# Cross-attention, then a gated feed-forward network, with layer norms and residuals

A Trainium2 kernel in raw Bass, and a series of changes to it. Each change is traced through the code, then its result is given.

The kernel handles 8192 rows as 16 tiles of 512. A first pass runs attention for tile 0 while the scalar engine rounds eleven weight pieces to float32r and the vector engine counts the elements that rounding altered; that count selects resident rounded weights or float32 chunks streamed through `ring`. Each later pass but the last, which has no attention steps, interleaves the feed-forward steps of tile `f` with the attention steps of tile `a = f + 1`, and every engine walks the same step list and emits its own part. Attention products use the four PSUM banks `ab`, feed-forward products the four banks `fb`, and activations are split into a rounded part and a remainder. Cross-engine order comes only from counted semaphores.

## The inputs

The reference program's inputs, by name, type and shape:

~~~text
x: float32 [32, 256, 256]
ctx_1024: float32 [32, 77, 256]
L0_xattn_Wq: float32 [256, 256]
L0_xattn_bq: float32 [256]
L0_xattn_Wk: float32 [256, 256]
L0_xattn_bk: float32 [256]
L0_xattn_Wv: float32 [256, 256]
L0_xattn_bv: float32 [256]
L0_xattn_Wo: float32 [256, 256]
L0_xattn_bo: float32 [256]
L0_ffn_w1_w: float32 [1024, 256]
L0_ffn_w1_s: float32 [1024]
L0_ffn_w2_w: float32 [1024, 256]
L0_ffn_w2_s: float32 [1024]
L0_ffn_h1_w: float32 [1024, 1024]
L0_ffn_h1_s: float32 [1024]
L0_ffn_h2_w: float32 [1024, 1024]
L0_ffn_h2_s: float32 [1024]
L0_ffn_w3_w: float32 [256, 1024]
L0_ffn_w3_s: float32 [256]
~~~

## The kernel

This version passes the check below.

~~~python
from contextlib import ExitStack
import concourse.bass as bass
from concourse import mybir
F32 = mybir.dt.float32
F32R = mybir.dt.float32r
I32 = mybir.dt.int32
ALU = mybir.AluOpType
ACT = mybir.ActivationFunctionType
AX_X = mybir.AxisListType.X
P = 128
B, TQ, TK, D = 32, 256, 77, 256
H = 8
HD = D // H
HID = 1024
TILE = 512
NB = TILE // TQ
NT = B // NB
NQ = TILE // P
KD = D // P
KH = HID // P
HG = H // 4
G2 = 2 * TK
G4 = 4 * TK
def column_of(head):
    g, r, second = head // 4, head % 4 // 2, head % 2
    return 4 * r + 2 * g + second
SCALE = float(HD) ** -0.5
EPS = 1e-5
MASKED = -3.0e38
CHUNK = 2048
STAGES = 7
ORDER = [
    ("L1", 0), ("T1", 0), ("L1", 1), ("KV", 0), ("L1", 2), ("Q", 0), ("L1", 3), ("S", 0),
    ("L1", 4), ("S", 1), ("L1", 5), ("S", 2), ("L1", 6), ("L1", 7), ("L1E", 0), ("S", 3),
    ("EXP", 0), ("EXP", 1), ("EXP", 2), ("EXP", 3),
    ("L2", 0), ("L2", 1), ("L2", 2), ("PT", 0), ("L2", 3), ("PT", 1), ("L2", 4), ("PV", 0),
    ("PT", 2), ("L2", 5), ("PT", 3), ("L2", 6), ("PV", 1), ("SEED", 0), ("L2", 7),
    ("L3", 0), ("O", 0), ("L3", 1), ("L3", 2), ("LN2S", 0), ("L3", 3), ("L3", 4), ("LN2A", 0),
    ("L3", 5), ("LN1S", 0), ("L3", 6), ("L3", 7), ("T2", 0), ("CTX", 0), ("L4", 0), ("LN1A", 0),
    ("L4", 1),
]
FFN = ("L1", "L1E", "L2", "L3", "L4")
NEXT = ("LN1S", "LN1A", "CTX")
def steps(ffn, att, nxt):
    return [(s, n) for s, n in ORDER if (ffn if s in FFN else nxt if s in NEXT else att)]
FIRST = [
    ("KV", 0), ("T1", 0), ("ROUND", 0), ("Q", 0), ("CHECK", 0), ("ROUND", 1), ("CHECK", 1), ("ROUND", 2),
    ("S", 0), ("S", 1), ("S", 2), ("S", 3), ("EXP", 0), ("ROUND", 3), ("EXP", 1), ("EXP", 2),
    ("EXP", 3), ("ROUND", 4), ("ROUND", 5), ("CHECK", 2), ("PT", 0), ("PT", 1), ("CHECK", 3), ("PV", 0),
    ("ROUND", 6), ("PT", 2), ("CHECK", 4), ("PT", 3), ("CHECK", 5), ("PV", 1), ("SEED", 0), ("ROUND", 7),
    ("CHECK", 6), ("CHECK", 7), ("O", 0), ("ROUND", 8), ("ROUND", 9), ("LN2S", 0), ("CHECK", 8), ("LN2A", 0),
    ("ROUND", 10), ("CHECK", 9), ("CHECK", 10), ("COUNT", 0), ("T2", 0), ("LN1S", 0), ("LN1A", 0), ("CTX", 0),
]
def build_kernel(nc, x, ctx_t, w_att, vectors, w1, w2, h1, h2, w3, out):
    x_tiles = x.rearrange("(t j p) d -> t p j d", j=NQ, p=P)
    out_tiles = out.rearrange("(t j p) d -> t p j d", j=NQ, p=P)
    ctx_tiles = ctx_t.rearrange("t p k c -> t p (k c)")
    with ExitStack() as es:
        def sem(name):
            return es.enter_context(nc.semaphore(name))
        slab_bytes = 211936
        es.enter_context(nc.sbuf_tensor("slab", [P, slab_bytes // 4], F32))
        base = nc.sbuf_base - slab_bytes
        top = [base]
        def put(name, shape, dt=F32, at=None):
            n = 4
            for s in shape[1:]:
                n *= s
            if at is None:
                at = top[0]
                top[0] += (n + 31) // 32 * 32
                assert top[0] <= base + slab_bytes, (name, top[0] - base)
            return nc.alloc_sbuf_tensor_at(name, shape, dt, offset=at), at
        w1_sb, _ = put("w1_sb", [P, KD, HID], F32R)
        w2_sb, _ = put("w2_sb", [P, KD, HID], F32R)
        h1_sb, _ = put("h1_sb", [P, KH, HID], F32R)
        h2_sb, _ = put("h2_sb", [P, KH, HID], F32R)
        w3_sb, _ = put("w3_sb", [P, KH, D], F32R)
        a_hi, a_hi_at = put("a_hi", [P, KH, TILE], F32R)
        a_lo, a_lo_at = put("a_lo", [P, KH, TILE], F32R)
        b_hi, b_hi_at = put("b_hi", [P, KH, TILE], F32R)
        b_lo, b_lo_at = put("b_lo", [P, KH, TILE], F32R)
        a_f32, _ = put("a_f32", [P, KH, TILE], at=a_lo_at)
        b_f32, _ = put("b_f32", [P, KH, TILE], at=b_lo_at)
        ln1_t, _ = put("ln1_t", [P, KD, TILE], at=b_lo_at)
        q_t, _ = put("q_t", [P, HG, TILE], at=b_lo_at + 4096)
        ctx_sb, _ = put("ctx_sb", [P, KD, NB * TK], at=b_lo_at + 8192)
        stage = [put(f"stage{i}", [P, CHUNK], at=[a_hi_at, a_lo_at, b_hi_at][i // 2] + 8192 * (i % 2))[0]
                 for i in range(STAGES - 1)]
        ln2_hi, ln2_at = put("ln2_hi", [P, KD, TILE], F32R)
        ln2_lo, _ = put("ln2_lo", [P, KD, TILE], F32R)
        attn_t, _ = put("attn_t", [TK, H, TQ], at=ln2_at)
        w_att_sb, _ = put("w_att_sb", [P, 4, KD, D])
        wq_sb, wk_sb, wv_sb, wo_sb = (w_att_sb[:, i] for i in range(4))
        x_in, _ = put("x_in", [P, NQ, D])
        xln, _ = put("xln", [P, NQ, D])
        x1_keep, keep_at = put("x1_keep", [P, NQ, D])
        out_sb, _ = put("out_sb", [P, NQ, D])
        stage.append(put("stage6", [P, CHUNK], at=keep_at)[0])
        k_diag, _ = put("k_diag", [P, HG, NB, G2])
        v_sb, _ = put("v_sb", [TK, NB, D])
        probs, probs_at = put("probs", [P, NQ, H * TK])
        heads_t, _ = put("heads_t", [P, KD, TILE], at=probs_at)
        x1, _ = put("x1", [P, NQ, D], at=probs_at + 2 * H * TK * 4)
        ring = [put(f"ring{i}", [P, P])[0] for i in range(2)]
        id32, _ = put("id32", [P, P])
        mask, _ = put("mask", [P, TK])
        n_small = 4 * KH + 2 * KD
        vec, _ = put("vec", [P, n_small + 3 * D])
        s1_sb, s2_sb, h1s_sb, h2s_sb = (vec[:, KH * i:KH * (i + 1)] for i in range(4))
        bq_sb, bk_sb = (vec[:, 4 * KH + KD * i:4 * KH + KD * (i + 1)] for i in range(2))
        bo_sb, bv_sb, s3_sb = (vec[:, n_small + D * i:n_small + D * (i + 1)] for i in range(3))
        mx, _ = put("mx", [P, NQ, H])
        total, _ = put("total", [P, NQ, H])
        rtotal, _ = put("rtotal", [P, NQ, H])
        st = [put(f"st{i}", [P, NQ, 6])[0] for i in range(2)]
        mv = [put(f"mv{i}", [P, NQ, 2])[0] for i in range(2)]
        veps = [put(f"veps{i}", [P, NQ])[0] for i in range(2)]
        rstd = [put(f"rstd{i}", [P, NQ])[0] for i in range(2)]
        spare, _ = put("spare", [P, 1])
        eps, _ = put("eps", [P, NQ])
        minus_half, _ = put("minus_half", [P, NQ])
        inexact, _ = put("inexact", [P, 11])
        inexact_row, _ = put("inexact_row", [P, 1])
        ones, _ = put("ones", [P, 1])
        flag, _ = put("flag", [1, 1], I32)
        fb = es.enter_context(nc.psum_tensor("ffn_banks", [P, 4, 512], F32))
        ab = es.enter_context(nc.psum_tensor("att_banks", [P, 4, 512], F32))
        x_loaded, ctx_loaded, stored = sem("x_loaded"), sem("ctx_loaded"), sem("stored")
        att_w_loaded, vec_loaded = sem("att_w_loaded"), sem("vec_loaded")
        staged = [sem(f"staged{i}") for i in range(STAGES)]
        ring_loaded = [sem("ring_loaded0"), sem("ring_loaded1")]
        ring_used = sem("ring_used")
        const_set, id_ready, kdiag_zero = sem("const_set"), sem("id_ready"), sem("kdiag_zero")
        dve_consts = sem("dve_consts")
        rounded, checked, row_summed = sem("rounded"), sem("checked"), sem("row_summed")
        flag_summed, flag_ready = sem("flag_summed"), sem("flag_ready")
        ln_stats = [sem("ln1_stats"), sem("ln2_stats")]
        ln_mv = [sem("ln1_mv"), sem("ln2_mv")]
        ln_veps = [sem("ln1_veps"), sem("ln2_veps")]
        ln_rstd = [sem("ln1_rstd"), sem("ln2_rstd")]
        ln_ready = [sem("ln1_ready"), sem("ln2_ready")]
        t1_ready, ln1t_done, k_ready, v_ready = sem("t1_ready"), sem("ln1t_done"), sem("k_ready"), sem("v_ready")
        k_done, v_done, q_ready, q_done = sem("k_done"), sem("v_done"), sem("q_ready"), sem("q_done")
        masked, s_ready, max_done, shifted, exp_done = sem("masked"), sem("s_ready"), sem("max_done"), sem("shifted"), sem("exp_done")
        sum_done, rsum_done, probs_ready = sem("sum_done"), sem("rsum_done"), sem("probs_ready")
        pt_ready, pt_act_done, pt_dve_done = sem("pt_ready"), sem("pt_act_done"), sem("pt_dve_done")
        pv_ready, heads_done, o_ready = sem("pv_ready"), sem("heads_done"), sem("o_ready")
        x1_seeded, x1_done, x1_kept = sem("x1_seeded"), sem("x1_done"), sem("x1_kept")
        t2_ready, ln2hi_done, ln2t_done = sem("t2_ready"), sem("ln2hi_done"), sem("ln2t_done")
        gate_ready, up_ready, silu_done, up_used = sem("gate_ready"), sem("up_ready"), sem("silu_done"), sem("up_used")
        h1_hi_done, h1_done = sem("h1_hi_done"), sem("h1_done")
        l2_ready, gelu2_done, h2_done = sem("l2_ready"), sem("gelu2_done"), sem("h2_done")
        l3_ready, gelu3_done, h3_done = sem("l3_ready"), sem("gelu3_done"), sem("h3_done")
        l4_ready, out_scaled, out_ready = sem("l4_ready"), sem("out_scaled"), sem("out_ready")
        pieces = []
        for dram, kept, cols in ((w1, w1_sb, HID), (w2, w2_sb, HID), (h1, h1_sb, HID), (h2, h2_sb, HID), (w3, w3_sb, D)):
            k_piece = CHUNK // cols
            for k in range(0, dram.shape[1], k_piece):
                pieces.append((dram[:, k:k + k_piece].rearrange("p k n -> p (k n)"),
                               kept[:, k:k + k_piece].rearrange("p k n -> p (k n)")))
        NP = len(pieces)
        def general_chunks(step, n):
            if step == "L1":
                return [w[:, k, n * P:(n + 1) * P] for w in (w1, w2) for k in range(KD)]
            if step in ("L2", "L3"):
                w = h1 if step == "L2" else h2
                return [w[:, k, n * P:(n + 1) * P] for k in range(KH)]
            if step == "L4":
                return [w3[:, k, c * P:(c + 1) * P] for _ in range(2) for c in range(KD) for k in range(KH)]
            return []
        CHUNKS = sum(len(general_chunks(s, n)) for s, n in ORDER if s in FFN)
        chunk_base = {}
        at = 0
        for s, n in ORDER:
            if s in FFN:
                chunk_base[s, n] = at
                at += len(general_chunks(s, n))
        block = es.enter_context(nc.Block())
        def whole_program(eng, one_pass):
            with eng.Fori(0, NT - 2) as f:
                one_pass(f, f + 1, True)
            one_pass(NT - 2, NT - 1, False)
            one_pass(NT - 1, None, False)
        @block.sync
        def _(sp):
            def load_x(t):
                src = x_tiles[t] if isinstance(t, int) else x_tiles[bass.ds(t, 1)].rearrange("a p j d -> (a p) j d")
                sp.dma_start(x_in[:], src).then_inc(x_loaded, 16)
            def load_ctx(t):
                src = ctx_tiles[t] if isinstance(t, int) else ctx_tiles[bass.ds(t, 1)].rearrange("a p c -> (a p) c")
                sp.dma_start(ctx_sb[:].rearrange("p k c -> p (k c)"), src).then_inc(ctx_loaded, 16)
            def load_piece(c):
                if c >= STAGES:
                    sp.wait_ge(checked, c - STAGES + 1)
                sp.dma_start(stage[c % STAGES][:], pieces[c][0]).then_inc(staged[c % STAGES], 16)
            def one_pass(f, a, nxt, general):
                for step, n in steps(True, a is not None, nxt) if f is not None else FIRST:
                    if step in FFN and general:
                        for i, src in enumerate(general_chunks(step, n)):
                            c = chunk_base[step, n] + i
                            sp.wait_ge(ring_used, CHUNKS * f + c + 1)
                            sp.dma_start(ring[c % 2][:], src).then_inc(ring_loaded[c % 2], 16)
                    if step == "CHECK" and n + STAGES < NP:
                        load_piece(n + STAGES)
                    if step == "SEED" and nxt:
                        sp.wait_ge(x1_seeded, a + 1)
                        load_x(a + 1)
                    if step == "CTX":
                        if f is None:
                            sp.wait_ge(v_ready, a + 1)
                        else:
                            sp.wait_ge(l3_ready, KH * f + KH)
                        load_ctx(a + 1)
                    if step == "L4" and n == 1:
                        sp.wait_ge(out_ready, 2 * f + 4)
                        dst = out_tiles[f] if isinstance(f, int) else out_tiles[bass.ds(f, 1)].rearrange("a p j d -> (a p) j d")
                        sp.dma_start(dst, out_sb[:]).then_inc(stored, 16)
            load_x(0)
            load_ctx(0)
            sp.dma_start(w_att_sb[:], w_att).then_inc(att_w_loaded, 16)
            sp.dma_start(vec[:], vectors).then_inc(vec_loaded, 16)
            for c in range(STAGES):
                load_piece(c)
            one_pass(None, 0, True, False)
            sp.wait_ge(flag_ready, 1)
            count = sp.value_load(flag[0:1, 0:1], min_val=0, max_val=1 << 23)
            with sp.If(count > 0):
                whole_program(sp, lambda f, a, nxt: one_pass(f, a, nxt, True))
            with sp.Else():
                whole_program(sp, lambda f, a, nxt: one_pass(f, a, nxt, False))
            sp.wait_ge(stored, 16 * (NT + 1))
        @block.tensor
        def _(pe):
            def product(psum, w_sb, rows, hi, lo, ready, base_n, w_is_moving=False):
                for k in range(rows):
                    if ready is not None:
                        pe.wait_ge(ready, base_n + k + 1)
                    for part, x_ap in enumerate((hi(k), lo(k))):
                        left, right = (x_ap, w_sb(k)) if w_is_moving else (w_sb(k), x_ap)
                        mm = nc.tensor.matmul(psum, left, right, start=(k == 0 and part == 0),
                                              stop=(k == rows - 1 and part == 1))
                return mm
            def product_general(psum, c, f, rows, hi, lo, ready, base_n, w_is_moving=False):
                for k in range(rows):
                    if ready is not None:
                        pe.wait_ge(ready, base_n + k + 1)
                    pe.wait_ge(ring_loaded[(c + k) % 2], (16 * (CHUNKS // 2)) * f + 16 * ((c + k) // 2 + 1))
                    for part, x_ap in enumerate((hi(k).bitcast(F32), lo(k).bitcast(F32))):
                        w_ap = ring[(c + k) % 2][:]
                        left, right = (x_ap, w_ap) if w_is_moving else (w_ap, x_ap)
                        mm = nc.tensor.matmul(psum, left, right, start=(k == 0 and part == 0),
                                              stop=(k == rows - 1 and part == 1))
                    mm.then_inc(ring_used, 1)
                return mm
            def signal(sem_, general):
                if general:
                    nc.tensor.drain().then_inc(sem_, 1)
            def one_pass(f, a, nxt, general):
                for step, n in steps(True, a is not None, nxt) if f is not None else FIRST:
                    c0 = chunk_base.get((step, n))
                    if step == "L1":
                        if n == 0:
                            pe.wait_ge(ln2t_done, f + 1)
                        if n == 1:
                            pe.wait_ge(out_scaled, 2 * f + 2)
                        for i, (w_sb, used, ready) in enumerate(((w1_sb, silu_done, gate_ready), (w2_sb, up_used, up_ready))):
                            if n >= 2:
                                pe.wait_ge(used, KH * f + n - 1)
                            bank = fb[:, 2 * (n % 2) + i, :]
                            hi, lo = (lambda k: ln2_hi[:, k, :]), (lambda k: ln2_lo[:, k, :])
                            if general:
                                product_general(bank, c0 + KD * i, f, KD, hi, lo, None, 0)
                                signal(ready, general)
                            else:
                                product(bank, lambda k: w_sb[:, k, n * P:(n + 1) * P], KD, hi, lo, None, 0).then_inc(ready, 1)
                    if step in ("L2", "L3"):
                        w_sb, src_hi, src_lo, h_done, ready, own = (
                            (h1_sb, a_hi, a_lo, h1_done, l2_ready, gelu2_done) if step == "L2"
                            else (h2_sb, b_hi, b_lo, h2_done, l3_ready, gelu3_done))
                        if n == 0 and step == "L2":
                            pe.wait_ge(silu_done, KH * f + KH - 1)
                        if n == 0 and step == "L3":
                            pe.wait_ge(gelu2_done, KH * f + KH - 3)
                        if n >= 4:
                            pe.wait_ge(own, KH * f + n - 3)
                        hi, lo = (lambda k: src_hi[:, k, :]), (lambda k: src_lo[:, k, :])
                        wait_h = h_done if n == 0 else None
                        bank = fb[:, n % 4, :]
                        if general:
                            product_general(bank, c0, f, KH, hi, lo, wait_h, KH * f)
                            signal(ready, general)
                        else:
                            product(bank, lambda k: w_sb[:, k, n * P:(n + 1) * P], KH, hi, lo, wait_h, KH * f).then_inc(ready, 1)
                    if step == "L4":
                        if n == 0:
                            pe.wait_ge(gelu3_done, KH * f + KH - 1)
                        for i in range(2):
                            j = 2 * n + i
                            hi, lo = (lambda k: a_hi[:, k, j * P:(j + 1) * P]), (lambda k: a_lo[:, k, j * P:(j + 1) * P])
                            wait_h = h3_done if j == 0 else None
                            if general:
                                for h in range(KD):
                                    product_general(fb[:, 2 + n, i * D + h * P:i * D + (h + 1) * P], c0 + (KD * i + h) * KH,
                                                    f, KH, hi, lo, wait_h if h == 0 else None, KH * f, w_is_moving=True)
                            else:
                                mm = product(fb[:, 2 + n, i * D:(i + 1) * D], lambda k: w3_sb[:, k, :], KH, hi, lo,
                                             wait_h, KH * f, w_is_moving=True)
                        if general:
                            signal(l4_ready, general)
                        else:
                            mm.then_inc(l4_ready, 1)
                    if step == "T1":
                        pe.wait_ge(ln_ready[0], a + 1)
                        for k in range(KD):
                            for j in range(NQ):
                                mm = nc.tensor.transpose(ab[:, k, j * P:(j + 1) * P], xln[:, j, k * P:(k + 1) * P], id32[:])
                        mm.then_inc(t1_ready, 1)
                    if step == "KV":
                        pe.wait_ge(ctx_loaded, 16 * (a + 1))
                        for m in range(HG):
                            for k in range(KD):
                                mm = nc.tensor.matmul(ab[:, 2, m * NB * TK:(m + 1) * NB * TK], wk_sb[:, k, m * P:(m + 1) * P],
                                                      ctx_sb[:, k, :], start=(k == 0), stop=(k == KD - 1))
                        mm.then_inc(k_ready, 1)
                        for b in range(NB):
                            for k in range(KD):
                                mm = nc.tensor.matmul(ab[0:TK, 3, b * D:(b + 1) * D], ctx_sb[:, k, b * TK:(b + 1) * TK],
                                                      wv_sb[:, k, :], start=(k == 0), stop=(k == KD - 1))
                        mm.then_inc(v_ready, 1)
                    if step == "Q":
                        pe.wait_ge(ln1t_done, a + 1)
                        for m in range(HG):
                            for k in range(KD):
                                mm = nc.tensor.matmul(ab[:, m, :], wq_sb[:, k, m * P:(m + 1) * P], ln1_t[:, k, :],
                                                      start=(k == 0), stop=(k == KD - 1))
                        mm.then_inc(q_ready, 1)
                    if step == "S":
                        if n == 0:
                            pe.wait_ge(q_done, a + 1)
                            pe.wait_ge(k_done, a + 1)
                            pe.wait_ge(v_done, a + 1)
                        if n >= 2:
                            pe.wait_ge(shifted, NQ * a + n - 1)
                        pair = 2 if n % 2 == 0 else 0
                        for g in range(HG):
                            for r in range(2):
                                rows = slice(64 * r, 64 * (r + 1))
                                mm = nc.tensor.matmul(ab[:, pair + r, g * G2:(g + 1) * G2], q_t[rows, g, n * P:(n + 1) * P],
                                                      k_diag[rows, g, n // (TQ // P), :], start=True, stop=True)
                        mm.then_inc(s_ready, 1)
                    if step == "PT":
                        pe.wait_ge(probs_ready, NQ * a + n + 1)
                        if n < 2:
                            pe.wait_ge(shifted, NQ * a + n + 3)
                        if n == 3:
                            pe.wait_ge(heads_done, NB * a + 1)
                        pair = (2, 0, 0, 2)[n]
                        for h in range(H):
                            mm = nc.tensor.transpose(ab[0:TK, pair + h // 4, (h % 4) * P:(h % 4 + 1) * P],
                                                     probs[:, n, column_of(h) * TK:(column_of(h) + 1) * TK], id32[:])
                        mm.then_inc(pt_ready, 1)
                    if step == "PV":
                        pe.wait_ge(pt_act_done, NQ * a + 2 * n + 2)
                        pe.wait_ge(pt_dve_done, NQ * a + 2 * n + 2)
                        bank = (2, 0)[n]
                        for g in range(HG):
                            for h in range(4):
                                mm = nc.tensor.matmul(ab[HD * h:HD * (h + 1), bank, g * TQ:(g + 1) * TQ],
                                                      v_sb[:, n, (4 * g + h) * HD:(4 * g + h + 1) * HD],
                                                      attn_t[:, 4 * g + h, :], start=True, stop=True)
                        mm.then_inc(pv_ready, 1)
                    if step == "O":
                        pe.wait_ge(heads_done, NB * a + NB)
                        for j in range(NQ):
                            for k in range(KD):
                                mm = nc.tensor.matmul(ab[:, 2 + j // 2, (j % 2) * D:(j % 2 + 1) * D],
                                                      heads_t[:, k, j * P:(j + 1) * P], wo_sb[:, k, :],
                                                      start=(k == 0), stop=(k == KD - 1))
                        mm.then_inc(o_ready, 1)
                    if step == "T2":
                        pe.wait_ge(ln_ready[1], a + 1)
                        for k in range(KD):
                            for j in range(NQ):
                                mm = nc.tensor.transpose(ab[:, k, j * P:(j + 1) * P], xln[:, j, k * P:(k + 1) * P], id32[:])
                        mm.then_inc(t2_ready, 1)
            pe.wait_ge(id_ready, 1)
            pe.wait_ge(att_w_loaded, 16)
            pe.wait_ge(kdiag_zero, 1)
            one_pass(None, 0, True, False)
            pe.wait_ge(row_summed, 1)
            nc.tensor.matmul(fb[0:1, 0, 0:1], inexact_row[:], ones[:], start=True, stop=True).then_inc(flag_summed, 1)
            pe.wait_ge(flag_ready, 1)
            count = pe.value_load(flag[0:1, 0:1], min_val=0, max_val=1 << 23)
            with pe.If(count > 0):
                whole_program(pe, lambda f, a, nxt: one_pass(f, a, nxt, True))
            with pe.Else():
                whole_program(pe, lambda f, a, nxt: one_pass(f, a, nxt, False))
        @block.scalar
        def _(act):
            def one_pass(f, a, nxt):
                for step, n in steps(True, a is not None, nxt) if f is not None else FIRST:
                    if step == "ROUND":
                        act.wait_ge(staged[n % STAGES], 16 * (n // STAGES + 1))
                        nc.scalar.copy(pieces[n][1], stage[n % STAGES][:]).then_inc(rounded, 1)
                    if step == "L1":
                        act.wait_ge(gate_ready, KH * f + n + 1)
                        nc.scalar.activation(a_f32[:, n, :], fb[:, 2 * (n % 2), :], ACT.Silu,
                                             scale=s1_sb[:, n:n + 1]).then_inc(silu_done, 1)
                    if step == "L1" and n == 0:
                        act.wait_ge(x1_done, f + 1)
                        act.wait_ge(out_ready, 2 * f + 2)
                        nc.scalar.copy(x1_keep[:], x1[:]).then_inc(x1_kept, 1)
                    if (step == "L1" and n > 0) or step == "L1E":
                        m = n - 1 if step == "L1" else KH - 1
                        act.wait_ge(up_used, KH * f + m + 1)
                        nc.scalar.copy(a_hi[:, m, :], a_f32[:, m, :]).then_inc(h1_hi_done, 1)
                    if step in ("L2", "L3"):
                        f32, hi, scale, ready, done = ((b_f32, b_hi, h1s_sb, l2_ready, gelu2_done) if step == "L2"
                                                       else (a_f32, a_hi, h2s_sb, l3_ready, gelu3_done))
                        act.wait_ge(ready, KH * f + n + 1)
                        nc.scalar.activation(f32[:, n, :], fb[:, n % 4, :], ACT.Gelu, scale=scale[:, n:n + 1])
                        nc.scalar.activation(hi[:, n, :], fb[:, n % 4, :], ACT.Gelu, scale=scale[:, n:n + 1]).then_inc(done, 1)
                    if step == "T1":
                        act.wait_ge(t1_ready, a + 1)
                        nc.scalar.copy(ln1_t[:], ab[:, 0:2, :]).then_inc(ln1t_done, 1)
                    if step == "KV":
                        act.wait_ge(k_ready, a + 1)
                        for g in range(HG):
                            for h in range(4):
                                rows = slice(HD * h, HD * (h + 1))
                                op = nc.scalar.activation(
                                    k_diag[rows, g, :, (h % 2) * TK:(h % 2 + 1) * TK],
                                    ab[rows, 2, g * NB * TK:(g + 1) * NB * TK].rearrange("p (b c) -> p b c", b=NB),
                                    ACT.Identity, bias=bk_sb[rows, g:g + 1])
                        op.then_inc(k_done, 1)
                    if step == "Q":
                        act.wait_ge(q_ready, a + 1)
                        for g in range(HG):
                            op = nc.scalar.activation(q_t[:, g, :], ab[:, g, :], ACT.Identity, bias=bq_sb[:, g:g + 1])
                        op.then_inc(q_done, 1)
                    if step == "EXP":
                        act.wait_ge(shifted, NQ * a + n + 1)
                        nc.scalar.activation(probs[:, n, :], probs[:, n, :], ACT.Exp, scale=SCALE).then_inc(exp_done, 1)
                    if step == "PT":
                        act.wait_ge(pt_ready, NQ * a + n + 1)
                        q0 = (n % 2) * P
                        nc.scalar.copy(attn_t[:, 0:4, q0:q0 + P],
                                       ab[0:TK, (2, 0, 0, 2)[n], :].rearrange("p (h q) -> p h q", h=4)).then_inc(pt_act_done, 1)
                    if step == "PV":
                        act.wait_ge(pv_ready, NB * a + n + 1)
                        nc.scalar.copy(heads_t[:, :, n * TQ:(n + 1) * TQ],
                                       ab[:, (2, 0)[n], :].rearrange("p (g q) -> p g q", g=HG)).then_inc(heads_done, 1)
                    if step == "T2":
                        act.wait_ge(t2_ready, a + 1)
                        nc.scalar.copy(ln2_hi[:], ab[:, 0:2, :]).then_inc(ln2hi_done, 1)
            act.wait_ge(vec_loaded, 16)
            act.wait_ge(kdiag_zero, 1)
            one_pass(None, 0, True)
            whole_program(act, one_pass)
        @block.vector
        def _(dve):
            def ln_stats_of(src, i, a):
                for j in range(NQ):
                    op = nc.vector.bn_stats(st[i][:, j, :], src[:, j, :])
                op.then_inc(ln_stats[i], 1)
                dve.wait_ge(ln_stats[i], a + 1)
                nc.vector.memset(spare[:], 0.0)
                for j in range(NQ):
                    op = nc.vector.bn_aggr(mv[i][:, j, :], st[i][:, j, :])
                op.then_inc(ln_mv[i], 1)
            def ln_apply(src, i, a):
                dve.wait_ge(ln_rstd[i], a + 1)
                for j in range(NQ):
                    op = nc.vector.tensor_scalar(xln[:, j, :], src[:, j, :], mv[i][:, j, 0:1], rstd[i][:, j:j + 1],
                                                 ALU.subtract, ALU.mult)
                op.then_inc(ln_ready[i], 1)
            def soften(n, a):
                p = probs[:, n, :].rearrange("p (h c) -> p h c", h=H)
                dve.wait_ge(exp_done, NQ * a + n + 1)
                nc.vector.tensor_reduce(total[:, n, :], p, AX_X, ALU.add).then_inc(sum_done, 1)
                dve.wait_ge(sum_done, NQ * a + n + 1)
                nc.vector.reciprocal(rtotal[:, n, :], total[:, n, :]).then_inc(rsum_done, 1)
                dve.wait_ge(rsum_done, NQ * a + n + 1)
                nc.vector.tensor_tensor(p, p, rtotal[:, n, :].unsqueeze(2).broadcast_to([P, H, TK]), ALU.mult)\
                    .then_inc(probs_ready, 1)
            def one_pass(f, a, nxt):
                for step, n in steps(True, a is not None, nxt) if f is not None else FIRST:
                    if step == "COUNT":
                        dve.wait_ge(checked, NP)
                        nc.vector.tensor_reduce(inexact_row[:], inexact[:], AX_X, ALU.add).then_inc(row_summed, 1)
                        dve.wait_ge(flag_summed, 1)
                        nc.vector.tensor_copy(flag[:], fb[0:1, 0, 0:1]).then_inc(flag_ready, 1)
                    if step == "CHECK":
                        dve.wait_ge(rounded, n + 1)
                        nc.vector.scalar_tensor_tensor(out=stage[n % STAGES][:], in0=stage[n % STAGES][:], scalar=1.0,
                                                       in1=pieces[n][1].bitcast(F32), op0=ALU.mult, op1=ALU.not_equal,
                                                       accum_out=inexact[:, n:n + 1]).then_inc(checked, 1)
                    if step == "L1":
                        dve.wait_ge(up_ready, KH * f + n + 1)
                        dve.wait_ge(silu_done, KH * f + n + 1)
                        nc.vector.scalar_tensor_tensor(out=a_f32[:, n, :], in0=fb[:, 2 * (n % 2) + 1, :], scalar=s2_sb[:, n:n + 1],
                                                       in1=a_f32[:, n, :], op0=ALU.mult, op1=ALU.mult).then_inc(up_used, 1)
                    if (step == "L1" and n > 0) or step == "L1E":
                        m = n - 1 if step == "L1" else KH - 1
                        dve.wait_ge(h1_hi_done, KH * f + m + 1)
                        nc.vector.tensor_tensor(a_lo[:, m, :], a_f32[:, m, :], a_hi[:, m, :].bitcast(F32), ALU.subtract)\
                            .then_inc(h1_done, 1)
                    if step in ("L2", "L3"):
                        f32, hi, lo, ready, done = ((b_f32, b_hi, b_lo, gelu2_done, h2_done) if step == "L2"
                                                    else (a_f32, a_hi, a_lo, gelu3_done, h3_done))
                        dve.wait_ge(ready, KH * f + n + 1)
                        nc.vector.tensor_tensor(lo[:, n, :], f32[:, n, :], hi[:, n, :].bitcast(F32), ALU.subtract).then_inc(done, 1)
                    if step == "L4":
                        dve.wait_ge(l4_ready, 2 * f + n + 1)
                        if n == 0:
                            dve.wait_ge(stored, 16 * f + 16)
                        nc.vector.tensor_tensor(out_sb[:, 2 * n:2 * n + 2, :],
                                                fb[:, 2 + n, :].rearrange("p (j d) -> p j d", j=2),
                                                s3_sb.unsqueeze(1).broadcast_to([P, 2, D]), ALU.mult).then_inc(out_scaled, 1)
                    if step == "KV":
                        dve.wait_ge(v_ready, a + 1)
                        nc.vector.tensor_tensor(v_sb[:], ab[0:TK, 3, :].rearrange("p (b d) -> p b d", b=NB),
                                                bv_sb[0:TK].unsqueeze(1).broadcast_to([TK, NB, D]), ALU.add).then_inc(v_done, 1)
                    if step == "S":
                        pair = 2 if n % 2 == 0 else 0
                        scores = ab[:, pair:pair + 2, 0:G4].rearrange("p g (h c) -> p g h c", h=4)
                        dve.wait_ge(s_ready, NQ * a + n + 1)
                        m = mx[:, n, :].rearrange("p (g h) -> p g h", g=HG)
                        p = probs[:, n, :].rearrange("p (g h c) -> p g h c", g=HG, h=4)
                        if n == 2 and not (isinstance(a, int) and a == 0):
                            dve.wait_ge(x1_kept, a)
                        if n % (TQ // P) == 0:
                            nc.vector.tensor_tensor(p, scores, mask[:].unsqueeze(1).unsqueeze(1).broadcast_to([P, HG, 4, TK]),
                                                    ALU.add).then_inc(masked, 1)
                            dve.wait_ge(masked, NB * a + n // 2 + 1)
                            scores = p
                        nc.vector.tensor_reduce(m, scores, AX_X, ALU.max).then_inc(max_done, 1)
                        dve.wait_ge(max_done, NQ * a + n + 1)
                        nc.vector.tensor_tensor(p, scores, m.unsqueeze(3).broadcast_to([P, HG, 4, TK]), ALU.subtract)\
                            .then_inc(shifted, 1)
                    if step == "EXP":
                        soften(n, a)
                    if step == "PT":
                        dve.wait_ge(pt_ready, NQ * a + n + 1)
                        q0 = (n % 2) * P
                        nc.vector.tensor_copy(attn_t[:, 4:8, q0:q0 + P],
                                              ab[0:TK, (2, 0, 0, 2)[n] + 1, :].rearrange("p (h q) -> p h q", h=4))\
                            .then_inc(pt_dve_done, 1)
                    if step == "O":
                        dve.wait_ge(o_ready, a + 1)
                        dve.wait_ge(x1_seeded, a + 1)
                        nc.vector.tensor_tensor(x1[:], ab[:, 2:4, :].rearrange("p c (j d) -> p (c j) d", d=D), x1[:], ALU.add)\
                            .then_inc(x1_done, 1)
                    if step == "LN2S":
                        dve.wait_ge(x1_done, a + 1)
                        ln_stats_of(x1, 1, a)
                    if step == "LN2A":
                        ln_apply(x1, 1, a)
                    if step == "T2":
                        dve.wait_ge(ln2hi_done, a + 1)
                        nc.vector.tensor_tensor(ln2_lo[:], ab[:, 0:2, :], ln2_hi[:].bitcast(F32), ALU.subtract).then_inc(ln2t_done, 1)
                    if step == "LN1S":
                        dve.wait_ge(x_loaded, 16 * (a + 2))
                        ln_stats_of(x_in, 0, a + 1)
                    if step == "LN1A":
                        ln_apply(x_in, 0, a + 1)
            nc.vector.memset(ones[:], 1.0).then_inc(out_scaled, 2)
            nc.vector.memset(eps[:], EPS)
            nc.vector.memset(minus_half[:], -0.5).then_inc(dve_consts, 1)
            nc.vector.memset(flag[:], 0).then_inc(ring_used, 2)
            nc.vector.memset(inexact_row[:], 0.0).then_inc(stored, 16)
            nc.vector.memset(k_diag[:], 0.0).then_inc(kdiag_zero, 1)
            dve.wait_ge(x_loaded, 16)
            ln_stats_of(x_in, 0, 0)
            ln_apply(x_in, 0, 0)
            dve.wait_ge(vec_loaded, 16)
            dve.wait_ge(out_ready, 2)
            one_pass(None, 0, True)
            whole_program(dve, one_pass)
        @block.gpsimd
        def _(pool):
            def rstd_of(i, a):
                pool.wait_ge(ln_mv[i], a + 1)
                nc.gpsimd.tensor_tensor(veps[i][:], mv[i][:, :, 1], eps[:], ALU.add).then_inc(ln_veps[i], 1)
                pool.wait_ge(ln_veps[i], a + 1)
                nc.gpsimd.tensor_tensor(rstd[i][:], veps[i][:], minus_half[:], ALU.pow).then_inc(ln_rstd[i], 1)
            def one_pass(f, a, nxt):
                for step, n in steps(True, a is not None, nxt) if f is not None else FIRST:
                    if step == "SEED":
                        pool.wait_ge(pt_ready, NQ * a + NQ)
                        if not (isinstance(a, int) and a == 0):
                            pool.wait_ge(x1_kept, a)
                        nc.gpsimd.tensor_tensor(x1[:], x_in[:], bo_sb.unsqueeze(1).broadcast_to([P, NQ, D]), ALU.add)\
                            .then_inc(x1_seeded, 1)
                    if step == "LN2S":
                        rstd_of(1, a)
                    if step == "LN1S":
                        rstd_of(0, a + 1)
                    if step == "L4":
                        half = slice(2 * n, 2 * n + 2)
                        pool.wait_ge(out_scaled, 2 * f + n + 3)
                        if n == 0:
                            pool.wait_ge(x1_kept, f + 1)
                        nc.gpsimd.tensor_tensor(out_sb[:, half, :], out_sb[:, half, :], x1_keep[:, half, :], ALU.add)\
                            .then_inc(out_ready, 1)
            nc.gpsimd.memset(id32[:], 0.0).then_inc(const_set, 1)
            nc.gpsimd.memset(mask[:], 0.0).then_inc(const_set, 1)
            pool.wait_ge(const_set, 2)
            nc.gpsimd.affine_select(out=id32[:], in_=id32[:], compare_op=ALU.not_equal, fill=1.0, base=0,
                                    pattern=[[-1, P]], channel_multiplier=1).then_inc(id_ready, 1)
            nc.gpsimd.affine_select(out=mask[:], in_=mask[:], compare_op=ALU.is_ge, fill=MASKED, base=0,
                                    pattern=[[-1, TK]], channel_multiplier=1).then_inc(out_ready, 2)
            pool.wait_ge(dve_consts, 1)
            rstd_of(0, 0)
            pool.wait_ge(vec_loaded, 16)
            one_pass(None, 0, True)
            whole_program(pool, one_pass)
def kernel(**inputs):
    import numpy as np
    import concourse.bacc as bacc
    from concourse import mybir as mb
    from concourse.bass_utils import run_bass_kernel_spmd
    def rows(name):
        w = np.asarray(inputs[name]).T
        return np.ascontiguousarray(w.reshape(-1, P, w.shape[1]).transpose(1, 0, 2))
    def per_feature(name):
        return np.asarray(inputs[name]).reshape(-1, P).T
    def over_rows(name):
        v = np.asarray(inputs[name])
        return np.broadcast_to(v, (P, v.shape[0]))
    ctx = np.asarray(inputs["ctx_1024"]).reshape(NT, NB * TK, KD, P)
    arrays = {
        "x": np.ascontiguousarray(np.asarray(inputs["x"]).reshape(B * TQ, D)),
        "ctx_t": np.ascontiguousarray(ctx.transpose(0, 3, 2, 1)),
        "w_att": np.ascontiguousarray(np.stack([rows("L0_xattn_" + n) for n in ("Wq", "Wk", "Wv", "Wo")], axis=1)),
        "vectors": np.ascontiguousarray(np.concatenate(
            [per_feature("L0_ffn_" + n) for n in ("w1_s", "w2_s", "h1_s", "h2_s")]
            + [per_feature("L0_xattn_" + n) for n in ("bq", "bk")]
            + [over_rows("L0_xattn_" + n) for n in ("bo", "bv")] + [over_rows("L0_ffn_w3_s")], axis=1)),
        "w1": rows("L0_ffn_w1_w"), "w2": rows("L0_ffn_w2_w"), "h1": rows("L0_ffn_h1_w"),
        "h2": rows("L0_ffn_h2_w"), "w3": rows("L0_ffn_w3_w"),
    }
    nc = bacc.Bacc("TRN2", target_bir_lowering=False, num_devices=1)
    dram = {f"in_{k}": v for k, v in arrays.items()}
    args = {k: nc.dram_tensor(f"in_{k}", v.shape, mb.dt.from_np(v.dtype), kind="ExternalInput").ap() for k, v in arrays.items()}
    out = nc.dram_tensor("out_0", (B * TQ, D), mb.dt.float32, kind="ExternalOutput").ap()
    build_kernel(nc, **args, out=out)
    result = run_bass_kernel_spmd(nc, [dram], core_ids=[0])
    return result.results[0]["out_0"].reshape(B, TQ, D)
~~~

## The check

Each version is built for the chip and then run in the instruction-level simulator with its race detector on. The run must end, and the outputs must be finite and agree with the reference within bounds. A version can fail by a data race (a PSUM bank conflict among them), a semaphore race, a deadlock, NaN or inf, wrong values, a read of memory that it has not written, or a refusal by the build. The simulator fills memory that was never written with NaN and refuses most reads of bytes that still belong to an earlier tile.

## Change 1, to the kernel above

~~~diff
--- before.py
+++ after.py
@@ -352,7 +352,7 @@
                     if step == "PT":
                         pe.wait_ge(probs_ready, NQ * a + n + 1)
                         if n < 2:
-                            pe.wait_ge(shifted, NQ * a + n + 3)
+                            pe.wait_ge(shifted, NQ * a + NQ)
                         if n == 3:
                             pe.wait_ge(heads_done, NB * a + 1)
                         pair = (2, 0, 0, 2)[n]
@@ -386,7 +386,6 @@
                         mm.then_inc(t2_ready, 1)
             pe.wait_ge(id_ready, 1)
             pe.wait_ge(att_w_loaded, 16)
-            pe.wait_ge(kdiag_zero, 1)
             one_pass(None, 0, True, False)
             pe.wait_ge(row_summed, 1)
             nc.tensor.matmul(fb[0:1, 0, 0:1], inexact_row[:], ones[:], start=True, stop=True).then_inc(flag_summed, 1)
~~~

The change makes the tensor engine's `PT` steps 0 and 1 wait for `shifted` at `NQ * a + NQ`, and removes its start-up wait on `kdiag_zero`. Two things are to be checked: whether `shifted` can reach `NQ * a + NQ` without any work queued behind `PT` step 0, and whether the zeroing of `k_diag` is still ordered before the `S` matmuls that read it.

The vector engine adds one to `shifted` per `S` step, so step 3 of pass `a` brings it to `4a + 4`. That step waits for `s_ready` at `4a + 4`, which the tensor engine signals in its own `S` step 3; tensor `S` steps 2 and 3 wait for only `4a + 1` and `4a + 2`. In `FIRST` and in `ORDER` all four `S` entries stand before `("PT", 0)`. They also stand before `("EXP", 0)`, whose `soften` yields the `probs_ready` count that `PT` step 0 awaits anyway. The `x1_kept` count that vector `S` step 2 needs when `a > 0` comes from `L1` step 0, the first entry of the pass. The fourth count needs nothing behind `PT` step 0.

One vector memset zeroes `k_diag` and raises `kdiag_zero`. The scalar engine runs `act.wait_ge(kdiag_zero, 1)` before `one_pass`, and the last of its eight `KV` activations raises `k_done`. Tensor `S` step 0 runs `pe.wait_ge(k_done, a + 1)` before its matmuls, and the only other tensor steps that read `k_diag` are `S` 1 to 3, which stand behind it. The zeroing precedes the fills, and the fills precede the reads.

Verdict: it passes the check.

Result: the version passed the check.

## Change 2, to the kernel above

~~~diff
--- before.py
+++ after.py
@@ -201,10 +201,8 @@
                             c = chunk_base[step, n] + i
                             sp.wait_ge(ring_used, CHUNKS * f + c + 1)
                             sp.dma_start(ring[c % 2][:], src).then_inc(ring_loaded[c % 2], 16)
-                    if step == "CHECK" and n + STAGES < NP:
-                        load_piece(n + STAGES)
-                    if step == "SEED" and nxt:
-                        sp.wait_ge(x1_seeded, a + 1)
+                    if step == "O" and nxt:
+                        sp.wait_ge(x1_done, a + 1)
                         load_x(a + 1)
                     if step == "CTX":
                         if f is None:
@@ -218,10 +216,8 @@
                         sp.dma_start(dst, out_sb[:]).then_inc(stored, 16)
             load_x(0)
             load_ctx(0)
+            sp.dma_start(vec[:], vectors).then_inc(vec_loaded, 16)
             sp.dma_start(w_att_sb[:], w_att).then_inc(att_w_loaded, 16)
-            sp.dma_start(vec[:], vectors).then_inc(vec_loaded, 16)
-            for c in range(STAGES):
-                load_piece(c)
             one_pass(None, 0, True, False)
             sp.wait_ge(flag_ready, 1)
             count = sp.value_load(flag[0:1, 0:1], min_val=0, max_val=1 << 23)
@@ -256,6 +252,12 @@
             def signal(sem_, general):
                 if general:
                     nc.tensor.drain().then_inc(sem_, 1)
+            def transpose_ln2(a):
+                pe.wait_ge(ln_ready[1], a + 1)
+                for k in range(KD):
+                    for j in range(NQ):
+                        mm = nc.tensor.transpose(ab[:, k, j * P:(j + 1) * P], xln[:, j, k * P:(k + 1) * P], id32[:])
+                mm.then_inc(t2_ready, 1)
             def one_pass(f, a, nxt, general):
                 for step, n in steps(True, a is not None, nxt) if f is not None else FIRST:
                     c0 = chunk_base.get((step, n))
~~~

The change removes both callers of `load_piece`, moves the next `load_x` from `SEED` to `O` behind `x1_done`, loads `vec` before `w_att_sb`, and defines `transpose_ln2` without calling it. Two things are to be checked: whether `x1_done` orders the reload of `x_in` after the `SEED` read of it, and whether every `staged` count that `ROUND` waits for is still produced.

`SEED` on the pool engine reads `x_in`, writes `x1` and raises `x1_seeded`. The vector engine's `O` waits for `x1_seeded` at `a + 1` before the addition that raises `x1_done`. A sync engine past `x1_done` is therefore past the `SEED` read, so the reload is ordered.

`ROUND` step 0 runs `act.wait_ge(staged[n % STAGES], 16 * (n // STAGES + 1))`, that is, `staged[0]` at 16. Only the transfer inside `load_piece` increments any `staged` semaphore, and `load_piece` now has no caller. `staged[0]` stays at 0, although eleven `ROUND` entries in `FIRST` depend on such counts.

The scalar engine finishes `KV` and `T1` and stops at `ROUND` 0. Its `Q` stands behind that, so `q_done` stays 0 and the tensor engine stops at `S` 0, which needs 1. The vector engine stops at `CHECK` 0, which needs `rounded` at 1. Its `O` is never reached, so `x1_done` stays 0 and the sync engine stops at `sp.wait_ge(x1_done, a + 1)`, needing 1. The pool engine's `SEED` lacks `pt_ready` at 4. No engine can move: a deadlock.

Verdict: it deadlocks.

Result: the version deadlocked.

~~~text
DeadlockException: Deadlock detected!
simulate(): machine quiescent with 34 timeline(s) still parked — deadlock:
  core 0 I-114: parked on SemWait { wait: SyncWait { sync_type: semaphore, id: 157, ant_name: Some("x1_done"), wait_mode: sem_ge_imm, wait_value: Some(1), wait_reg: None }, receive_overhead_ns: 0 }
  core 0 I-2034: parked on SemWait { wait: SyncWait { sync_type: semaphore, id: 141, ant_name: Some("q_done"), wait_mode: sem_ge_imm, wait_value: Some(1), wait_reg: None }, receive_overhead_ns: 12 }
  core 0 I-6538: parked on SemWait { wait: SyncWait { sync_type: semaphore, id: 105, ant_name: Some("staged0"), wait_mode: sem_ge_imm, wait_value: Some(16), wait_reg: None }, receive_overhead_ns: 8 }
[cut]
~~~

## Change 3, to the kernel above

~~~diff
--- before.py
+++ after.py
@@ -203,8 +203,8 @@
                             sp.dma_start(ring[c % 2][:], src).then_inc(ring_loaded[c % 2], 16)
                     if step == "CHECK" and n + STAGES < NP:
                         load_piece(n + STAGES)
-                    if step == "SEED" and nxt:
-                        sp.wait_ge(x1_seeded, a + 1)
+                    if step == "O" and nxt:
+                        sp.wait_ge(x1_done, a + 1)
                         load_x(a + 1)
                     if step == "CTX":
                         if f is None:
@@ -218,8 +218,8 @@
                         sp.dma_start(dst, out_sb[:]).then_inc(stored, 16)
             load_x(0)
             load_ctx(0)
+            sp.dma_start(vec[:], vectors).then_inc(vec_loaded, 16)
             sp.dma_start(w_att_sb[:], w_att).then_inc(att_w_loaded, 16)
-            sp.dma_start(vec[:], vectors).then_inc(vec_loaded, 16)
             for c in range(STAGES):
                 load_piece(c)
             one_pass(None, 0, True, False)
@@ -256,6 +256,12 @@
             def signal(sem_, general):
                 if general:
                     nc.tensor.drain().then_inc(sem_, 1)
+            def transpose_ln2(a):
+                pe.wait_ge(ln_ready[1], a + 1)
+                for k in range(KD):
+                    for j in range(NQ):
+                        mm = nc.tensor.transpose(ab[:, k, j * P:(j + 1) * P], xln[:, j, k * P:(k + 1) * P], id32[:])
+                mm.then_inc(t2_ready, 1)
             def one_pass(f, a, nxt, general):
                 for step, n in steps(True, a is not None, nxt) if f is not None else FIRST:
                     c0 = chunk_base.get((step, n))
~~~

The change moves the next `load_x` from `SEED` to `O` behind `x1_done`, loads `vec` before `w_att_sb`, and defines `transpose_ln2` without calling it. Two things are to be checked: whether `x1_done` orders the reload of `x_in` after the `SEED` read of it, and whether `x1_done` can be reached without any transfer that the sync engine issues after that wait.

The pool engine's `SEED` reads `x_in` and raises `x1_seeded`. The vector engine's `O` waits for `x1_seeded` and `o_ready`, both at `a + 1`, before the addition that raises `x1_done`. The layer-norm reads of `x_in` are covered too: `ln_apply` raises `ln_ready[0]`, tensor `T1` waits for it, and tensor `O` stands behind `T1`. Passing `x1_done` means every read of the old `x_in` is over, and `LN1S`, which needs the new one, stands after `O` in both lists.

In `FIRST`, pieces 0 to 6 are sent before `one_pass`. `n + STAGES < NP` is `n + 7 < 11`, so `CHECK` 0 to 3 send pieces 7 to 10, and all four stand before `("O", 0)`. The vector queue needs only pieces 0 to 7 to reach `O`. In later passes `("L3", 0)` is the last feed-forward entry before `O`, and in the general branch its eight chunks are issued before the wait. The next `x` and context loads and the store are not needed for this `x1_done`, so the wait always ends.

Verdict: it passes the check.

Result: the version passed the check.

## Change 4, on top of change 1

~~~diff
--- before.py
+++ after.py
@@ -20,10 +20,9 @@
 KH = HID // P
 HG = H // 4
 G2 = 2 * TK
-G4 = 4 * TK
+SLOT = 256
 def column_of(head):
-    g, r, second = head // 4, head % 4 // 2, head % 2
-    return 4 * r + 2 * g + second
+    return 2 * (head % 4) + head // 4
 SCALE = float(HD) ** -0.5
 EPS = 1e-5
 MASKED = -3.0e38
@@ -97,7 +96,7 @@
         x1_keep, keep_at = put("x1_keep", [P, NQ, D])
         out_sb, _ = put("out_sb", [P, NQ, D])
         stage.append(put("stage6", [P, CHUNK], at=keep_at)[0])
-        k_diag, _ = put("k_diag", [P, HG, NB, G2])
+        k_t, _ = put("k_t", [P, HG, NB * TK])
         v_sb, _ = put("v_sb", [TK, NB, D])
         probs, probs_at = put("probs", [P, NQ, H * TK])
         heads_t, _ = put("heads_t", [P, KD, TILE], at=probs_at)
@@ -131,7 +130,7 @@
         staged = [sem(f"staged{i}") for i in range(STAGES)]
         ring_loaded = [sem("ring_loaded0"), sem("ring_loaded1")]
         ring_used = sem("ring_used")
-        const_set, id_ready, kdiag_zero = sem("const_set"), sem("id_ready"), sem("kdiag_zero")
+        const_set, id_ready = sem("const_set"), sem("id_ready")
         dve_consts = sem("dve_consts")
         rounded, checked, row_summed = sem("rounded"), sem("checked"), sem("row_summed")
         flag_summed, flag_ready = sem("flag_summed"), sem("flag_ready")
@@ -342,12 +341,13 @@
                             pe.wait_ge(v_done, a + 1)
                         if n >= 2:
                             pe.wait_ge(shifted, NQ * a + n - 1)
-                        pair = 2 if n % 2 == 0 else 0
+                        keys = (n // (TQ // P)) * TK
                         for g in range(HG):
-                            for r in range(2):
-                                rows = slice(64 * r, 64 * (r + 1))
-                                mm = nc.tensor.matmul(ab[:, pair + r, g * G2:(g + 1) * G2], q_t[rows, g, n * P:(n + 1) * P],
-                                                      k_diag[rows, g, n // (TQ // P), :], start=True, stop=True)
+                            at = (n % 2) * SLOT + g * TK
+                            for h in range(4):
+                                rows = slice(HD * h, HD * (h + 1))
+                                mm = nc.tensor.matmul(ab[:, h, at:at + TK], q_t[rows, g, n * P:(n + 1) * P],
+                                                      k_t[rows, g, keys:keys + TK], start=True, stop=True)
                         mm.then_inc(s_ready, 1)
                     if step == "PT":
                         pe.wait_ge(probs_ready, NQ * a + n + 1)
@@ -426,12 +426,8 @@
                     if step == "KV":
                         act.wait_ge(k_ready, a + 1)
                         for g in range(HG):
-                            for h in range(4):
-                                rows = slice(HD * h, HD * (h + 1))
-                                op = nc.scalar.activation(
-                                    k_diag[rows, g, :, (h % 2) * TK:(h % 2 + 1) * TK],
-                                    ab[rows, 2, g * NB * TK:(g + 1) * NB * TK].rearrange("p (b c) -> p b c", b=NB),
-                                    ACT.Identity, bias=bk_sb[rows, g:g + 1])
+                            op = nc.scalar.activation(k_t[:, g, :], ab[:, 2, g * NB * TK:(g + 1) * NB * TK],
+                                                      ACT.Identity, bias=bk_sb[:, g:g + 1])
                         op.then_inc(k_done, 1)
                     if step == "Q":
                         act.wait_ge(q_ready, a + 1)
@@ -454,7 +450,6 @@
                         act.wait_ge(t2_ready, a + 1)
                         nc.scalar.copy(ln2_hi[:], ab[:, 0:2, :]).then_inc(ln2hi_done, 1)
             act.wait_ge(vec_loaded, 16)
-            act.wait_ge(kdiag_zero, 1)
             one_pass(None, 0, True)
             whole_program(act, one_pass)
         @block.vector
@@ -522,21 +517,21 @@
                         nc.vector.tensor_tensor(v_sb[:], ab[0:TK, 3, :].rearrange("p (b d) -> p b d", b=NB),
                                                 bv_sb[0:TK].unsqueeze(1).broadcast_to([TK, NB, D]), ALU.add).then_inc(v_done, 1)
                     if step == "S":
-                        pair = 2 if n % 2 == 0 else 0
-                        scores = ab[:, pair:pair + 2, 0:G4].rearrange("p g (h c) -> p g h c", h=4)
+                        at = (n % 2) * SLOT
+                        scores = ab[:, :, at:at + G2].rearrange("p h (g c) -> p h g c", g=HG)
                         dve.wait_ge(s_ready, NQ * a + n + 1)
-                        m = mx[:, n, :].rearrange("p (g h) -> p g h", g=HG)
-                        p = probs[:, n, :].rearrange("p (g h c) -> p g h c", g=HG, h=4)
+                        m = mx[:, n, :].rearrange("p (h g) -> p h g", g=HG)
+                        p = probs[:, n, :].rearrange("p (h g c) -> p h g c", g=HG, h=4)
                         if n == 2 and not (isinstance(a, int) and a == 0):
                             dve.wait_ge(x1_kept, a)
                         if n % (TQ // P) == 0:
-                            nc.vector.tensor_tensor(p, scores, mask[:].unsqueeze(1).unsqueeze(1).broadcast_to([P, HG, 4, TK]),
+                            nc.vector.tensor_tensor(p, scores, mask[:].unsqueeze(1).unsqueeze(1).broadcast_to([P, 4, HG, TK]),
                                                     ALU.add).then_inc(masked, 1)
                             dve.wait_ge(masked, NB * a + n // 2 + 1)
                             scores = p
                         nc.vector.tensor_reduce(m, scores, AX_X, ALU.max).then_inc(max_done, 1)
                         dve.wait_ge(max_done, NQ * a + n + 1)
-                        nc.vector.tensor_tensor(p, scores, m.unsqueeze(3).broadcast_to([P, HG, 4, TK]), ALU.subtract)\
+                        nc.vector.tensor_tensor(p, scores, m.unsqueeze(3).broadcast_to([P, 4, HG, TK]), ALU.subtract)\
                             .then_inc(shifted, 1)
                     if step == "EXP":
                         soften(n, a)
@@ -569,7 +564,6 @@
             nc.vector.memset(minus_half[:], -0.5).then_inc(dve_consts, 1)
             nc.vector.memset(flag[:], 0).then_inc(ring_used, 2)
             nc.vector.memset(inexact_row[:], 0.0).then_inc(stored, 16)
-            nc.vector.memset(k_diag[:], 0.0).then_inc(kdiag_zero, 1)
             dve.wait_ge(x_loaded, 16)
             ln_stats_of(x_in, 0, 0)
             ln_apply(x_in, 0, 0)
~~~

The change replaces `k_diag` with a dense `k_t`, computes scores per head in 32-row matmuls, and spreads each `S` step over four banks in alternating slots. Two things are to be checked: whether `column_of`, the row slices and the `(h g c)` views agree on each head's place, and whether the waits keep `S` matmul writes to `ab` apart from vector-engine reads of the same banks.

Head `4g + h` occupies rows `32h` to `32h + 31` of group `g` in both `q_t` and `k_t`. Its scores go to bank `h` of `ab` at offset `g * TK` in the step's slot, and the `(h g c)` view gives it block `2h + g` of `probs`. `column_of` returns `2 * (head % 4) + head // 4`, the same block, so the layouts agree.

`S` step 0 puts eight matmuls into columns 0 to 153 of all four banks and raises `s_ready` to 1. The vector engine passes that wait and starts the mask addition, which reads those columns from all four banks. Tensor `S` step 1 comes next in `FIRST`; its waits exist only for `n == 0` and `n >= 2`, so it writes columns 256 to 409 of the same banks, over the same partitions, unordered against that read. The Trainium skill's page "PSUM — Partial Sum Buffer" states that a collision is per bank and 32-partition quadrant, even on disjoint columns.

A second fault follows: `S` step 2 waits only for `shifted` at `4a + 1`, while the vector engine may be reading step 1's slot. Step 1 against step 0 is met first, a data race.

Verdict: it fails with a data race.

Result: the version failed with a data race.

~~~text
PsumBankConflict: PSUM bank conflict (core 0): DVE READ(att_banks) and the earlier PE WRITE(att_banks) both use PSUM bank 4, partitions 0-31, and nothing orders them: the earlier instruction is PE instruction #33 and engine DVE is only synchronized with PE instructions through #28. Two engines may not access one 2048-byte PSUM bank within the same 32-partition quadrant at the same time, reads included and whether or not their bytes overlap (here partitions 0-127 on PE and 0-127 on DVE): the bank is one single-ported RAM per partition and the hardware does not arbitrate. On trn2 the NEFF runs to completion and NRT reports TRAINIUM_NC_ERROR_TYPE_PSUM_COLLISION (NRT_EXEC_COMPLETED_WITH_ERR, code 1004), a colliding read can return corrupted data and a colliding Activation or DVE write is mostly dropped; measured for every pairing of a PE write, an Activation read or write and a DVE read or write in one block, clean across quadrants and across banks. Order the two with a semaphore wait, or put them on different banks. (neuron-cc's scheduler fences such pairs, in a pass concourse does not run; Tile serializes the accesses to each PSUM bank.)
[cut]
~~~

## Change 5, to the kernel above

~~~diff
--- before.py
+++ after.py
@@ -386,7 +386,6 @@
                         mm.then_inc(t2_ready, 1)
             pe.wait_ge(id_ready, 1)
             pe.wait_ge(att_w_loaded, 16)
-            pe.wait_ge(kdiag_zero, 1)
             one_pass(None, 0, True, False)
             pe.wait_ge(row_summed, 1)
             nc.tensor.matmul(fb[0:1, 0, 0:1], inexact_row[:], ones[:], start=True, stop=True).then_inc(flag_summed, 1)
~~~

The change removes the tensor engine's start-up wait on `kdiag_zero` and leaves the scalar engine's wait on it in place. Two things are to be checked: whether `k_done` orders the whole zeroing of `k_diag` before the `S` matmuls that read it, and whether the memset of `ones` is still ordered before the matmul that signals `flag_summed`.

The memset of `k_diag` covers all `[P, HG, NB, G2]` elements and raises `kdiag_zero` once. An `S` matmul reads 64 rows and 154 columns, half of which only this memset writes, since each 32-row activation fills one 77-column block per batch. The scalar engine runs `act.wait_ge(kdiag_zero, 1)` before any `KV` activation, and the eighth activation raises `k_done`. Tensor `S` step 0 runs `pe.wait_ge(k_done, a + 1)`. Through that chain the whole memset precedes the first read; `KV`, `T1` and `Q`, which come earlier on the tensor engine, do not touch `k_diag`.

`ones` is written by the first instruction of the vector stream. The matmul raising `flag_summed` follows `pe.wait_ge(row_summed, 1)`, and `row_summed` is raised by the `COUNT` reduction in that same stream, behind `dve.wait_ge(checked, NP)` with `NP` equal to 11. The Trainium skill's page "PSUM — Partial Sum Buffer" states that the VectorE queue is strict FIFO, so the reduction stands behind the memset and all eleven `CHECK` instructions. The matmul finds `ones` written.

Verdict: it passes the check.

Result: the version passed the check.
